# A change to a kernel

A Trainium2 kernel in raw Bass. Each change is traced through the code before it is run; then its result is given, and at the end why.

## The inputs

From the reference program:

~~~python
kernel_name = 'mk_gnn_preln_d1_gnn_r64_0878eb'
_drawn_inputs = setup_inputs
def setup_inputs(seed: int=0):
    np.random.seed(seed)
    _w = jnp.asarray
    def _rec_inputs():
        import jax
        import jax.numpy as jnp
        _gk = jax.random.key(seed)
        x = -0.000202 + 1 * jax.random.normal(jax.random.fold_in(_gk, 1), (100000, 64), jnp.float32)
        src = jax.random.randint(jax.random.fold_in(_gk, 2), (25000,), 0, 100000, jnp.int32)
        dst = jax.random.randint(jax.random.fold_in(_gk, 3), (25000,), 0, 100000, jnp.int32)
        _o = jnp.argsort(dst, stable=True)
        src = src[_o]
        dst = dst[_o]
        edge_attr_32 = 0.000189758 + 1.00013 * jax.random.normal(jax.random.fold_in(_gk, 11), (25000, 32), jnp.float32)
        return (x, src, dst, edge_attr_32)
    x, src, dst, edge_attr_32 = _rec_inputs()
    def _L0_gnn_setup():
        import jax, jax.numpy as jnp
        import numpy as np
        N_NODES = 100000
        N_EDGES = 25000
        NODE_F = 64
        EDGE_F = 32
        BN_EPS = 1e-05
        key = jax.random.key(seed)
        ks = jax.random.split(key, 8)
        in_dim = 2 * NODE_F + EDGE_F
        scale = 1.0 / np.sqrt(in_dim)
        return {'node_attrs': jax.random.normal(ks[0], (N_NODES, NODE_F), jnp.float32), 'edge_index': jax.random.randint(ks[1], (2, N_EDGES), 0, N_NODES, jnp.int64), 'edge_attrs': jax.random.normal(ks[2], (N_EDGES, EDGE_F), jnp.float32), 'W_f': jax.random.normal(ks[3], (in_dim, NODE_F), jnp.float32) * scale, 'b_f': jnp.zeros((NODE_F,), jnp.float32), 'W_s': jax.random.normal(ks[4], (in_dim, NODE_F), jnp.float32) * scale, 'b_s': jnp.zeros((NODE_F,), jnp.float32), 'gamma': jnp.ones((NODE_F,), jnp.float32), 'beta': jnp.zeros((NODE_F,), jnp.float32)}
    _L0_gnn_all = _L0_gnn_setup()
    _L0_gnn_in = {k: v for k, v in _L0_gnn_all.items() if k in ('W_f', 'b_f', 'W_s', 'b_s', 'gamma', 'beta')}
    del _L0_gnn_all
    return {'x': x, 'src': src, 'dst': dst, 'edge_attr_32': edge_attr_32, 'L0_gnn_W_f': _L0_gnn_in['W_f'], 'L0_gnn_b_f': _L0_gnn_in['b_f'], 'L0_gnn_W_s': _L0_gnn_in['W_s'], 'L0_gnn_b_s': _L0_gnn_in['b_s'], 'L0_gnn_gamma': _L0_gnn_in['gamma'], 'L0_gnn_beta': _L0_gnn_in['beta']}
def setup_inputs(seed=0):
    import zlib
    import numpy as np
    out = dict(_drawn_inputs(seed))
    spreads = {'L0_gnn_b_f': (0.0, 0.8),
     'L0_gnn_b_s': (0.0, 0.8),
     'L0_gnn_gamma': (1.0, 0.2),
     'L0_gnn_beta': (0.0, 0.1)}
    factors = {}
    for name, (base, spread) in spreads.items():
        noise = np.random.default_rng([zlib.crc32(name.encode()), seed]).standard_normal(out[name].shape)
        drawn = base * np.exp(spread * noise) if base else spread * noise
        out[name] = jnp.asarray(drawn.astype(out[name].dtype))
    for name, factor in factors.items():
        out[name] = (out[name] * factor).astype(out[name].dtype)
    return out
~~~

## The kernel

This version passes the check below. Parts that the changes do not touch are left out, as marked.

~~~python
from contextlib import ExitStack
import concourse.bass as bass
from concourse import mybir
F32 = mybir.dt.float32
BF16 = mybir.dt.bfloat16
I32 = mybir.dt.int32
ALU = mybir.AluOpType
ACT = mybir.ActivationFunctionType
AX = mybir.AxisListType
P = 128
# ... lines 11 to 17 stand in the diff
E_COLS = EDGES // P
E_REST = EDGES - P * E_COLS
ALL_TILES = E_COLS + 1
GROUPS = ALL_TILES // TILES
LAST = GROUPS - 1
N_ROWS = NODES // P
N_REST = NODES - P * N_ROWS
LAST_ROWS = N_ROWS - BULK * LAST
UNROLL = 6
ITERS = LAST // UNROLL
SKEW = UNROLL - 1
STEPS = GROUPS + SKEW
# ... lines 30 to 39 stand in the diff
K_BLK = 32
BLOCKS = [(r, min(S_BLK, SPILL * BULK - r)) for r in range(0, SPILL * BULK, S_BLK)]
SPILLED_BLOCKS = len(BLOCKS)
BLOCKS += [(r, min(K_BLK, N_ROWS - r)) for r in range(SPILL * BULK, N_ROWS, K_BLK)]
NB = len(BLOCKS)
M_BUFS = 9
SQ_ROWS = 16
SQ_BUFS = 3
Y_ROWS = 32
BANK_ROWS = 8
SPLIT = 3
class Group:
    def __init__(self, it, off):
        self.it, self.off = it, off
    def back(self, n):
        return Group(self.it, self.off - n)
    @property
    def known(self):
        return isinstance(self.it, int)
    @property
    def n(self):
        return self.it * UNROLL + self.off
    def slot(self, ring):
        return self.off % ring
    def uses(self, ring):
        return self.it * (UNROLL // ring) + self.off // ring
    def exists(self):
        return not self.known or 0 <= self.n < GROUPS
    def nodes(self):
        return not self.known or SKEW <= self.n < STEPS
    @property
    def first_row(self):
        return 0 if self.exists() else GATHERED
    @property
    def end_row(self):
        return ROWS if self.nodes() else GATHERED
def wait_group(eng, sem, g, per=1):
    if not g.known or g.n >= 0:
        eng.wait_ge(sem, per * (g.n + 1) if per > 1 else g.n + 1)
def in_steps(g):
    return not g.known or 0 <= g.n < STEPS
def run_groups(eng, step, extra):
    for u in range(UNROLL):
        step(Group(0, u))
    with eng.Fori(1, ITERS) as it:
        for u in range(UNROLL):
            step(Group(it, u))
    for u in range(GROUPS - LAST + extra):
        step(Group(ITERS, u))
def build(nc, x, src, dst, ea, w_f, b_f, w_s, b_s, gamma, beta, out, msgs, y_spill):
    x_rows = x[0:P * N_ROWS, :].rearrange("(p r) f -> p r f", p=P)
    ea_tiles = ea[0:P * E_COLS, :].rearrange("(p t) f -> p t f", p=P)
    m_rows = msgs[0:P * N_ROWS, :].rearrange("(p r) f -> p r f", p=P)
    out_rows = out[0:P * N_ROWS, :].rearrange("(p r) f -> p r f", p=P)
    with ExitStack() as outer:
        def sem(name):
            return outer.enter_context(nc.semaphore(name))
        def keep(name, shape, dt=F32):
            return outer.enter_context(nc.sbuf_tensor(name, shape, dt))
        y_kept = keep("y_kept", [P, KEPT_ROWS, F])
        ones = keep("ones", [P, P])
        ident = keep("ident", [P, P])
        eps_col = keep("eps_col", [P, 1])
        one_col = keep("one_col", [P, 1])
        msg_sum = keep("msg_sum", [P, F])
        stage_one(nc, sem, x, src, dst, ea, w_f, b_f, w_s, b_s, msgs, y_spill,
                  x_rows, ea_tiles, m_rows, y_kept, ones, ident, eps_col, one_col, msg_sum)
        stage_two(nc, sem, msgs, y_spill, gamma, beta, out, m_rows, out_rows,
                  y_kept, ones, ident, eps_col, msg_sum)
def stage_one(nc, sem, x, src, dst, ea, w_f, b_f, w_s, b_s, msgs, y_spill,
              x_rows, ea_tiles, m_rows, y_kept, ones, ident, eps_col, one_col, msg_sum):
    with ExitStack() as ctx:
        def sb(name, shape, dt=F32):
            return ctx.enter_context(nc.sbuf_tensor(name, shape, dt))
        def ps(name, shape):
            return ctx.enter_context(nc.psum_tensor(name, shape, F32))
        ids = sb("ids", [P, 2, ALL_TILES], I32)
        src_f = sb("src_f", [P, ALL_TILES])
# ... lines 118 to 124 stand in the diff
        b_row = sb("b_row", [1, TILES, 2 * F])
        own = sb("own", [P, UNROLL, TILES])
        gidx = sb("gidx", [P, UNROLL, 2, TILES], I32)
        xg = sb("xg", [P, SLOTS, ROWS, F])
        eas = sb("eas", [P, SLOTS, TILES, EF])
# ... lines 130 to 134 left out
        row_rstd = sb("row_rstd", [P, ROWS])
        z_t = sb("z_t", [P, TILES, P])
        ea_t = sb("ea_t", [P, P])
        spl = sb("spl", [P, TILES, 2 * F])
# ... lines 139 to 146 stand in the diff
        comb = sb("comb", [P, UNROLL, TILES, F])
        ps_z = ps("ps_z", [P, TILES, P])
        ps_e = ps("ps_e", [P, P])
# ... lines 150 to 156 stand in the diff
        w_cleared = sem("w_cleared")
        masks_set = sem("masks_set")
        masks_made = sem("masks_made")
        consts = sem("consts")
        prep = sem("prep")
        zeros_set = sem("zeros_set")
        table_zeroed = sem("table_zeroed")
        x_loaded = [sem(f"x_loaded{i}") for i in range(SLOTS)]
        ea_loaded = [sem(f"ea_loaded{i}") for i in range(SLOTS)]
        gathered = [sem(f"gathered{i}") for i in range(SLOTS)]
# ... lines 167 to 184 left out
        spl_done = sem("spl_done")
        soft_done = sem("soft_done")
        gate_done = sem("gate_done")
# ... lines 188 to 194 stand in the diff
        moved_done = sem("moved_done")
        target_done = sem("target_done")
        accumulated = sem("accumulated")
        slots_free = sem("slots_free")
# ... lines 199 to 203 left out
        def _(sp):
            for c, v in enumerate((src, dst)):
                sp.dma_start(ids[:, c, 0:E_COLS],
                             v[0:P * E_COLS].rearrange("(p t) -> p t", p=P)).then_inc(ids_loaded, 16)
                sp.dma_start(ids[0:E_REST, c, E_COLS:ALL_TILES],
                             v[P * E_COLS:EDGES].rearrange("(p t) -> p t", t=1)).then_inc(ids_loaded, 16)
                sp.dma_start(ids[E_REST:P, c, E_COLS:ALL_TILES],
                             v[0:P - E_REST].rearrange("(p t) -> p t", t=1)).then_inc(ids_loaded, 16)
            def load_nodes(g):
                slot = g.slot(SLOTS)
                wait_group(sp, y_done, g.back(SLOTS))
                if g.known and g.n == STEPS - 1:
                    sp.dma_start(xg[:, slot, GATHERED:GATHERED + LAST_ROWS, :],
                                 x_rows[:, BULK * LAST:N_ROWS, :]).then_inc(x_loaded[slot], 16)
                    sp.dma_start(xg[0:N_REST, slot, GATHERED + LAST_ROWS, :],
                                 x[P * N_ROWS:NODES, :]).then_inc(x_loaded[slot], 16)
                else:
                    sp.dma_start(xg[:, slot, GATHERED:ROWS, :],
                                 x_rows[:, bass.ds((g.n - SKEW) * BULK, BULK), :]).then_inc(x_loaded[slot], 16)
            def load_edges(g):
                slot = g.slot(SLOTS)
                wait_group(sp, ea_turned, g.back(SLOTS))
                if g.known and g.n == LAST:
                    sp.dma_start(eas[:, slot, 0:TILES - 1, :],
                                 ea_tiles[:, E_COLS - TILES + 1:E_COLS, :]).then_inc(ea_loaded[slot], 16)
                    sp.dma_start(eas[0:E_REST, slot, TILES - 1, :],
                                 ea[P * E_COLS:EDGES, :]).then_inc(ea_loaded[slot], 16)
                    sp.dma_start(eas[E_REST:P, slot, TILES - 1, :],
                                 ea[0:P - E_REST, :]).then_inc(ea_loaded[slot], 16)
# ... lines 233 to 235 left out
            def load(g):
                if g.nodes():
                    load_nodes(g)
                if g.exists():
                    load_edges(g)
# ... lines 241 to 295 stand in the diff
                step(Group(ITERS, u))
            pool.wait_ge(accumulated, 16 * ALL_TILES)
        @block.vector
        def _(dve):
            dve.memset(zeros[:, :], 0.0).then_inc(zeros_set, 1)
            dve.memset(w_e[:, :, :], 0.0).then_inc(w_cleared, 1)
            dve.wait_ge(ids_loaded, 96)
            dve.tensor_copy(gidx[:, 0, :, :], ids[:, :, 0:TILES]).then_inc(staged, 1)
            dve.memset(ones[:, :], 1.0)
# ... lines 305 to 316 stand in the diff
            dve.tensor_tensor(small[:, 3:4], src_f[:, E_COLS:ALL_TILES], small[:, 2:3],
                              ALU.subtract).then_inc(prep, 1)
            dve.wait_ge(prep, 3)
            dve.tensor_scalar(src_f[:, E_COLS:ALL_TILES], small[:, 3:4], small[:, 1:2], small[:, 2:3],
                              ALU.mult, ALU.add).then_inc(prep, 1)
            dve.wait_ge(prep, 4)
            dve.tensor_copy(own[:, 0, :], src_f[:, 0:TILES]).then_inc(own_staged, 1)
            def stage_indices(g):
                dve.tensor_copy(gidx[:, g.slot(UNROLL), :, :],
                                ids[:, :, bass.ds(g.n * TILES, TILES)]).then_inc(staged, 1)
                wait_group(dve, target_done, g.back(UNROLL))
                dve.tensor_copy(own[:, g.slot(UNROLL), :],
                                src_f[:, bass.ds(g.n * TILES, TILES)]).then_inc(own_staged, 1)
            def sums(g):
                slot, rows = g.slot(SLOTS), slice(g.first_row, g.end_row)
                if g.exists():
                    dve.wait_ge(gathered[slot], 16 * GATHERED * g.uses(SLOTS) + 16 * GATHERED)
                if g.nodes():
                    extra = 16 * (X_LAST - 1) if g.known and g.n == STEPS - 1 else 0
                    dve.wait_ge(x_loaded[slot], 16 * (g.uses(SLOTS) - len(range(slot, SKEW, SLOTS))) + 16 + extra)
                wait_group(dve, centred, g.back(1))
                dve.tensor_reduce(row_sum[:, rows], xg[:, slot, rows, :], AX.X, ALU.add).then_inc(summed, 1)
            def centre(g):
                wait_group(dve, summed, g)
                if g.back(2).exists():
                    wait_group(dve, z_turned, g.back(2))
                wait_group(dve, y_done, g.back(2))
                rows = slice(g.first_row, g.end_row)
                dve.scalar_tensor_tensor(
                    out=xc[:, g.slot(2), rows, :],
                    in0=row_sum[:, rows].unsqueeze(2).to_broadcast([P, g.end_row - g.first_row, F]),
                    scalar=-1.0 / F, in1=xg[:, g.slot(SLOTS), rows, :], op0=ALU.mult, op1=ALU.add,
                ).then_inc(centred, 1)
            def sum_squares(g):
                wait_group(dve, squared, g)
# ... lines 352 to 384 stand in the diff
                wait_group(dve, msg_done, g.back(1))
                wait_group(dve, gate_done, g.back(1))
                dve.scalar_tensor_tensor(out=soft[:, :, :], in0=ps_v[g.slot(2)][:, :, :], scalar=0.0, in1=spl[:, :, :],
                                         op0=ALU.max, op1=ALU.add).then_inc(soft_done, 1)
            def normalise(g):
                wait_group(dve, rstd_done, g)
                rows = slice(g.first_row, g.end_row)
                h = xc[:, g.slot(2), rows, :]
                dve.scalar_tensor_tensor(out=h, in0=h, scalar=0.0,
                                         in1=row_rstd[:, rows].unsqueeze(2)
                                         .to_broadcast([P, g.end_row - g.first_row, F]),
                                         op0=ALU.max, op1=ALU.mult).then_inc(h_done, 1)
            def residual(g, spill):
                if not g.nodes():
                    dve.sem_inc(y_done, 1)
# ... lines 400 to 404 left out
                dve.tensor_tensor(y_kept[:, bass.ds(row, BULK), :], xc[:, g.slot(2), GATHERED:ROWS, :],
                                  xg[:, g.slot(SLOTS), GATHERED:ROWS, :], ALU.add).then_inc(y_done, 1)
            def message(g):
                wait_group(dve, gate_done, g)
                wait_group(dve, comb_done, g.back(1))
                dve.tensor_tensor(msg[:, :, :], gate[:, :, :], soft[:, :, F:2 * F], ALU.mult).then_inc(msg_done, 1)
            def step(g, spill):
                if g.back(3).exists():
                    message(g.back(3))
                if g.back(-1).exists():
                    stage_indices(g.back(-1))
                if in_steps(g.back(1)):
                    sum_squares(g.back(1))
                if in_steps(g):
                    sums(g)
                    centre(g)
                if in_steps(g.back(1)):
# ... lines 422 to 428 stand in the diff
            step(Group(0, 0), True)
            dve.wait_ge(w_loaded, 16 * (4 + 2 * TILES + 2 * TILES))
            dve.tensor_scalar(w_z[:, 0:F], w_z[:, 0:F], -1.0, None, ALU.mult)
            dve.tensor_scalar(w_e[:, :, 0:F], w_e[:, :, 0:F], -1.0, None, ALU.mult)
            dve.tensor_scalar(b_row[:, :, 0:F], b_row[:, :, 0:F], -1.0, None, ALU.mult).then_inc(prep, 1)
            for u in range(1, UNROLL):
                step(Group(0, u), True)
            first_kept = (SPILL + 1 + SKEW) // UNROLL
            with dve.Fori(1, first_kept) as it:
                for u in range(UNROLL):
                    step(Group(it, u), True)
            with dve.Fori(first_kept, ITERS) as it:
                for u in range(UNROLL):
                    step(Group(it, u), False)
            for u in range(STEPS - LAST + 1):
                step(Group(ITERS, u), False)
        @block.scalar
        def _(act):
            act.preload_act_table_set("natural_log_exp_and_others")
            act.wait_ge(zeros_set, 1)
            whole = N_ROWS // BULK * BULK
            def zero_table(u):
                n = whole // ZERO_PARTS
                act.dma_start(m_rows[:, u * n:(u + 1) * n, :].rearrange("p (n r) f -> p n (r f)", r=BULK),
                              zeros[:, :].unsqueeze(1).to_broadcast([P, n // BULK, BULK * F])
                              ).then_inc(table_zeroed, 16)
                if u == ZERO_PARTS - 1:
# ... lines 456 to 464 stand in the diff
                wait_group(act, ssq_done, g.back(1))
                rows = slice(g.first_row, g.end_row)
                act.activation(sq[:, rows, :], xc[:, g.slot(2), rows, :], ACT.Square).then_inc(squared, 1)
            def rstd(g):
                wait_group(act, ssq_done, g)
                wait_group(act, rstd_done, g.back(1))
                rows = slice(g.first_row, g.end_row)
                act.activation(row_lnv[:, rows], row_ssq[:, rows], ACT.Ln, bias=eps_col[:, 0:1],
                               scale=1.0 / F).then_inc(lnv_done, 1)
                wait_group(act, lnv_done, g)
                wait_group(act, h_done, g.back(1))
                act.activation(row_rstd[:, rows], row_lnv[:, rows], ACT.Exp, scale=-0.5).then_inc(rstd_done, 1)
            def gates(g):
                wait_group(act, soft_done, g)
                wait_group(act, msg_done, g.back(1))
                act.activation(gate[:, :, :], soft[:, :, 0:F], ACT.Exp, scale=-1.0).then_inc(gate_done, 1)
# ... lines 481 to 486 left out
            def softplus_log(g):
                wait_group(act, v_done, g)
                wait_group(act, soft_done, g.back(1))
                act.activation(spl[:, :, :], ps_v[g.slot(2)][:, :, :], ACT.Abs).then_inc(spl_steps, 1)
                act.wait_ge(spl_steps, 2 * g.n + 1)
# ... lines 492 to 500 stand in the diff
                row = (g.n - SKEW) * BULK
                act.dma_start(y_spill[:, bass.ds(row, BULK), :],
                              y_kept[:, bass.ds(row, BULK), :]).then_inc(spilled, 16)
            def step(g, spills):
                if in_steps(g.back(1)):
                    rstd(g.back(1))
                if g.back(2).exists():
                    softplus_log(g.back(2))
                if in_steps(g):
                    square(g)
                if g.back(1).exists():
                    copy_turned(g.back(1))
                if g.back(2).exists():
# ... lines 514 to 519 stand in the diff
                zero_table(u)
            act.wait_ge(w_cleared, 1)
            for c, (w, b) in enumerate(((w_f, b_f), (w_s, b_s))):
                cols = slice(c * F, (c + 1) * F)
                act.dma_start(w_z[0:F, cols], w[0:F, :]).then_inc(w_loaded, 16)
                act.dma_start(w_z[F:2 * F, cols], w[F:2 * F, :]).then_inc(w_loaded, 16)
                for j in range(TILES):
                    act.dma_start(w_e[j * EF:(j + 1) * EF, j, cols], w[2 * F:2 * F + EF, :]).then_inc(w_loaded, 16)
                    act.dma_start(b_row[0:1, j, cols], b.rearrange("(a f) -> a f", a=1)).then_inc(w_loaded, 16)
            for u in range(UNROLL):
                for k in range(ZERO_AHEAD + 2 * u, min(ZERO_AHEAD + 2 * u + 2, ZERO_PARTS)):
                    zero_table(k)
                step(Group(0, u), True)
            first_kept = (SPILL + 1 + SKEW) // UNROLL
            with act.Fori(1, first_kept) as it:
                for u in range(UNROLL):
                    step(Group(it, u), True)
            with act.Fori(first_kept, ITERS) as it:
                for u in range(UNROLL):
                    step(Group(it, u), False)
            for u in range(STEPS - LAST + 1):
                step(Group(ITERS, u), False)
# ... lines 542 to 544 left out
        def _(pe):
            pe.wait_ge(masks_made, 2)
            pe.wait_ge(consts, 1)
            pe.wait_ge(prep, 5)
            pe.matmul(ps_sum[:, :], zeros[:, 0:P], zeros[:, 0:F], start=True, stop=True,
                      skip_group_check=True).then_inc(sum_started, 1)
            def turn_edges(g):
                extra = 16 * (EA_LAST - 1) if g.known and g.n == LAST else 0
                pe.wait_ge(ea_loaded[g.slot(SLOTS)], 16 * g.uses(SLOTS) + 16 + extra)
                wait_group(pe, ea_copied, g.back(1))
                pe.transpose(ps_e[:, :], eas[:, g.slot(SLOTS), :, :].rearrange("p t f -> p (t f)"),
# ... lines 556 to 561 stand in the diff
                                    ident[:, :], start=True, stop=True)
                ins.then_inc(src_spread, 1)
            def turn_z(g):
                wait_group(pe, h_done, g)
                wait_group(pe, z_copied, g.back(1))
                for j in range(TILES):
                    ins = pe.transpose(ps_z[:, j, :],
                                       xc[:, g.slot(2), 2 * j:2 * j + 2, :].rearrange("p c f -> p (c f)"),
                                       ident[:, :])
                ins.then_inc(z_turned, 1)
            def products(g):
# ... lines 573 to 576 left out
                pe.matmul(v[:, :, :].rearrange("p t f -> p (t f)"), ones[0:1, :],
                          b_row[0:1, :, :].rearrange("p t f -> p (t f)"), start=True, stop=True)
                for j in range(TILES):
                    pe.matmul(v[:, j, :], ea_t[:, :], w_e[:, j, :], start=False, stop=True,
                              skip_group_check=True)
                    ins = pe.matmul(v[:, j, :], z_t[:, j, :], w_z[:, :], start=False, stop=True,
# ... lines 583 to 603 stand in the diff
                    ins = pe.matmul(ps_sum[:, :], w[:, :], msg[:, j, :], start=False, stop=True, skip_group_check=True)
                ins.then_inc(comb_done, 1)
            def step(g):
                if g.back(3).exists():
                    combine(g.back(3))
                if g.back(1).exists():
                    turn_edges(g.back(1))
                    turn_z(g.back(1))
                    products(g.back(1))
                    spread_sources(g.back(1))
            run_groups(pe, step, 3)
def stage_two(nc, sem, msgs, y_spill, gamma, beta, out, m_rows, out_rows, y_kept, ones, ident, eps_col, msg_sum):
    with ExitStack() as ctx:
        def sb(name, shape, dt=F32):
            return ctx.enter_context(nc.sbuf_tensor(name, shape, dt))
        m_buf = sb("m_buf", [P, M_BUFS, max(n for _, n in BLOCKS), F])
        m_rest = sb("m_rest", [N_REST, F])
# ... lines 621 to 626 left out
        var = sb("var", [P, F])
        lnv = sb("lnv", [P, F])
        scale = sb("scale", [P, F])
# ... lines 630 to 636 stand in the diff
        ps_tot = ps_all[:, SQ_BUFS * SQ_ROWS, :]
        ps_y = [ps_all[:, i * Y_ROWS:(i + 1) * Y_ROWS, :] for i in range(2)]
        m_loaded = [sem(f"m_loaded{i}") for i in range(M_BUFS)]
# ... lines 640 to 653 left out
        split_done = sem("split_done")
# ... lines 655 to 657 left out
        rest_done = sem("rest_done")
# ... lines 659 to 664 left out
        rest_row = (LAST - SPILL) * BULK + LAST_ROWS
# ... lines 666 to 673 left out
        def y_of(b):
            r0, n = BLOCKS[b]
            if b >= SPILLED_BLOCKS:
                return y_kept[:, r0 - SPILL * BULK:r0 - SPILL * BULK + n, :]
            return y_kept[:, b * S_BLK:b * S_BLK + n, :]
        takes = {}
        for b in range(SPILLED_BLOCKS):
            lo, hi = b * S_BLK, b * S_BLK + BLOCKS[b][1]
            over = [i for i, k in enumerate(order) if k >= SPILLED_BLOCKS
                    and BLOCKS[k][0] - SPILL * BULK < hi and BLOCKS[k][0] - SPILL * BULK + BLOCKS[k][1] > lo]
            takes[b] = max(over)
# ... lines 685 to 690 left out
        def _(sp):
# ... lines 692 to 695 left out
            sp.dma_start(m_rest[:, :], msgs[P * N_ROWS:NODES, :]).then_inc(rest_loaded, 16)
            sp.dma_start(gam[:, :], gamma.rearrange("(a f) -> a f", a=1).to_broadcast([P, F])).then_inc(affine_loaded, 16)
            sp.dma_start(bet[:, :], beta.rearrange("(a f) -> a f", a=1).to_broadcast([P, F])).then_inc(affine_loaded, 16)
            for i in range(M_BUFS, NB):
                b = order[i]
                r0, n = BLOCKS[b]
                if b < SPILLED_BLOCKS:
                    sp.wait_ge(y_summed, sums_of(takes[b]))
                    sp.dma_start(y_of(b), y_spill[:, r0:r0 + n, :]).then_inc(y_loaded[b], 16)
# ... lines 705 to 707 left out
        def _(act):
            for k, (b, r, n) in enumerate(parts):
# ... lines 710 to 713 left out
                ins = act.activation(ps_sq[k % SQ_BUFS][:, 0:n, :], m_buf[:, b % M_BUFS, r:r + n, :], ACT.Square)
                ins.then_inc(part_squared, 1)
                if r + n == BLOCKS[b][1]:
                    act.wait_ge(part_squared, k + 1)
                    act.sem_inc(block_squared, 1)
            act.wait_ge(rest_loaded, 16)
            act.wait_ge(part_added, len(parts) - SQ_BUFS + 1)
            act.activation(ps_sq[len(parts) % SQ_BUFS][0:N_REST, 0, :], m_rest[:, :], ACT.Square).then_inc(part_squared, 1)
            act.wait_ge(var_ready, 1)
            act.activation(lnv[:, :], var[:, :], ACT.Ln, bias=eps_col[:, 0:1]).then_inc(ln_ready, 1)
            act.wait_ge(ln_ready, 1)
            act.activation(var[:, :], lnv[:, :], ACT.Exp, scale=-0.5).then_inc(rstd_ready, 1)
# ... lines 726 to 729 left out
            act.wait_ge(rest_done, 3)
            act.dma_start(out[P * N_ROWS:NODES, :], m_rest[:, :]).then_inc(rest_stored, 16)
            for k in range(M_BUFS):
                last = max(i for i in range(NB) if buf_of(i) == k)
                act.wait_ge(stored[k], 16 * stores_of(last))
            act.wait_ge(rest_stored, 16)
        @block.tensor
# ... lines 737 to 743 stand in the diff
                    pe.wait_ge(y_loaded[b], 16)
                if k >= 2:
# ... lines 746 to 759 stand in the diff
                dve.wait_ge(part_squared, k + 1)
                if k:
                    dve.wait_ge(part_added, k)
                dve.tensor_tensor(sq_acc[:, 0:n, :], sq_acc[:, 0:n, :], ps_sq[k % SQ_BUFS][:, 0:n, :],
                                  ALU.add).then_inc(part_added, 1)
# ... lines 765 to 767 left out
            dve.tensor_tensor(sq_acc[0:N_REST, 0, :], sq_acc[0:N_REST, 0, :], ps_sq[k % SQ_BUFS][0:N_REST, 0, :],
                              ALU.add).then_inc(part_added, 1)
            dve.wait_ge(part_added, k + 1)
            dve.tensor_reduce(sq_row[:, :], sq_acc[:, :, :].rearrange("p r f -> p f r"), AX.X,
                              ALU.add).then_inc(acc_reduced, 1)
            dve.tensor_scalar(mean[:, :], msg_sum[:, :], 1.0 / NODES, None, ALU.mult).then_inc(chain, 1)
            dve.wait_ge(chain, 1)
            dve.tensor_tensor(mean2[:, :], mean[:, :], mean[:, :], ALU.mult).then_inc(chain, 1)
            dve.wait_ge(chain, 2)
            dve.wait_ge(total_ready, 1)
            dve.scalar_tensor_tensor(out=var[:, :], in0=ps_tot, scalar=1.0 / NODES, in1=mean2[:, :],
                                     op0=ALU.mult, op1=ALU.subtract).then_inc(var_ready, 1)
            dve.wait_ge(rstd_ready, 1)
            dve.wait_ge(affine_loaded, 32)
            dve.tensor_tensor(scale[:, :], var[:, :], gam[:, :], ALU.mult).then_inc(chain, 1)
            dve.wait_ge(chain, 3)
            dve.tensor_tensor(mean2[:, :], mean[:, :], scale[:, :], ALU.mult).then_inc(chain, 1)
# ... lines 785 to 791 stand in the diff
                if k < SPLIT - 1:
# ... lines 793 to 814 stand in the diff
                m = m_buf[:, buf_of(i), 0:n, :]
                dve.wait_ge(m_loaded[buf_of(i)], 16 * loads_of(i))
                dve.tensor_tensor(m, m, scale[:, :].unsqueeze(1).to_broadcast([P, n, F]), ALU.mult).then_inc(scaled, 1)
                dve.wait_ge(scaled, i + 1)
                while k < len(y_parts) and y_parts[k][0] == i:
                    _, r, w = y_parts[k]
                    dve.wait_ge(y_summed, k + 1)
# ... lines 822 to 827 stand in the diff
    import numpy as _np
    import concourse.bacc as _bacc
    from concourse.bass_utils import run_bass_kernel_spmd as _run
# ... lines 831 to 836 left out
    out = nc.dram_tensor("out_dram", (NODES, F), F32, kind="ExternalOutput").ap()
    msgs = nc.dram_tensor("msgs_dram", (NODES + DUMP, F), F32, kind="Internal").ap()
    y_spill = nc.dram_tensor("y_spill_dram", (P, SPILL * BULK, F), F32, kind="Internal").ap()
    build(nc, *args, out, msgs, y_spill)
    r = _run(nc, [arrays], core_ids=[0])
    return r.results[0]["out_dram"]
~~~

## The check

Each version is built for the chip and then run in the instruction-level simulator with its race detector on. The run must end, and the outputs must be finite and agree with the reference within bounds. A version can fail by a data race, a semaphore race, a deadlock, NaN or inf, wrong values, a read of memory that it has not written, or a refusal by the build. The simulator fills memory that was never written with NaN and refuses most reads of bytes that still belong to an earlier tile.

## Change 1, to the kernel above

~~~diff
--- before.py
+++ after.py
@@ -11,7 +11,6 @@
 NODES, EDGES, F, EF = 100000, 25000, 64, 32
 EPS = 1e-5
 TILES = 4
-PAIRS = TILES // 2
 GATHERED = 2 * TILES
 BULK = 16
 ROWS = GATHERED + BULK
@@ -30,10 +29,10 @@
 SLOTS = 3
 SPILL = 18
 KEPT_ROWS = (GROUPS - SPILL) * BULK
-ACC_LAG = 5
+ACC_LAG = 8
 ZERO_PARTS = 12
 ZERO_AHEAD = 3
-DUMP = 3 * P
+DUMP = (TILES + 1) * P
 assert ALL_TILES == TILES * GROUPS and ITERS * UNROLL == LAST and UNROLL % SLOTS == 0
 assert 0 < LAST_ROWS < BULK
 S_BLK = 32
@@ -118,7 +117,7 @@
         dump_row = sb("dump_row", [P, TILES])
         small = sb("small", [P, 4])
         real = sb("real", [P, P])
-        earlier = sb("earlier", [P, P])
+        upto = sb("upto", [P, P])
         zeros = sb("zeros", [P, BULK * F])
         w_z = sb("w_z", [P, 2 * F])
         w_e = sb("w_e", [P, TILES, 2 * F])
@@ -139,8 +138,11 @@
         soft = sb("soft", [P, TILES, 2 * F])
         gate = sb("gate", [P, TILES, F])
         msg = sb("msg", [P, TILES, F])
-        same = sb("same", [P, PAIRS, 2, 2 * P])
-        before = sb("before", [P, PAIRS, 2, P])
+        same = sb("same", [P, TILES, TILES, P])
+        not_later = sb("not_later", [P, TILES, P])
+        matches = sb("matches", [P, TILES])
+        no_later = sb("no_later", [P, TILES])
+        later = sb("later", [P, TILES])
         gap = sb("gap", [P, TILES])
         moved = sb("moved", [P, TILES])
         target = sb("target", [P, UNROLL, TILES], I32)
@@ -150,7 +152,6 @@
         ps_v = [ps(f"ps_v{i}", [P, TILES, 2 * F]) for i in range(2)]
         ps_src = ps("ps_src", [P, TILES, P])
         ps_c = ps("ps_c", [P, TILES, F])
-        ps_n = ps("ps_n", [P, TILES])
         ps_sum = ps("ps_sum", [P, F])
         ids_loaded = sem("ids_loaded")
         w_loaded = sem("w_loaded")
@@ -188,7 +189,9 @@
         msg_done = sem("msg_done")
         src_spread = sem("src_spread")
         same_done = sem("same_done")
-        before_done = sem("before_done")
+        same_steps = sem("same_steps")
+        not_later_done = sem("not_later_done")
+        later_done = sem("later_done")
         comb_done = sem("comb_done")
         comb_copied = sem("comb_copied")
         gap_done = sem("gap_done")
@@ -241,55 +244,45 @@
             run_groups(sp, load, SKEW)
         @block.gpsimd
         def _(pool):
-            pool.sem_inc(slots_free, PAIRS * UNROLL - 1)
+            pool.sem_inc(slots_free, UNROLL - 1)
             pool.memset(ident[:, :], 0.0).then_inc(masks_set, 1)
-            pool.memset(earlier[:, :], 1.0).then_inc(masks_set, 1)
+            pool.memset(upto[:, :], 1.0).then_inc(masks_set, 1)
             pool.wait_ge(masks_set, 2)
             pool.affine_select(out=ident[:, :], in_=ident[:, :], compare_op=ALU.not_equal, fill=1.0,
                                base=0, pattern=[[-1, P]], channel_multiplier=1).then_inc(masks_made, 1)
-            pool.affine_select(out=earlier[:, :], in_=earlier[:, :], compare_op=ALU.is_gt, fill=0.0,
-                               base=0, pattern=[[1, P]], channel_multiplier=-1).then_inc(masks_made, 1)
-            def gather(g, q):
-                s = g.slot(SLOTS)
-                for j in (2 * q, 2 * q + 1):
+            pool.affine_select(out=upto[:, :], in_=upto[:, :], compare_op=ALU.is_ge, fill=0.0,
+                               base=0, pattern=[[-1, P]], channel_multiplier=1).then_inc(masks_made, 1)
+            def gather(g):
+                slot = g.slot(SLOTS)
+                for j in range(TILES):
                     for c in range(2):
                         pool.indirect_dma_start(
-                            xg[:, s, 2 * j + c, :], None, x,
+                            xg[:, slot, 2 * j + c, :], None, x,
                             bass.IndirectOffsetOnAxis(ap=gidx[:, g.slot(UNROLL), c, j:j + 1], axis=0),
-                        ).then_inc(gathered[s], 16)
-            def accumulate(g, q):
-                if g.known:
-                    pairs = g.n * PAIRS + q
-                    if pairs:
-                        pool.wait_ge(accumulated, 32 * pairs)
-                else:
-                    pool.wait_ge(accumulated, 32 * PAIRS * g.n + 32 * q)
+                        ).then_inc(gathered[slot], 16)
+            def accumulate(g):
+                wait_group(pool, comb_copied, g)
+                wait_group(pool, target_done, g)
+                wait_group(pool, accumulated, g.back(1), 16 * TILES)
                 pool.sem_inc(slots_free, 1)
-                for j in (2 * q, 2 * q + 1):
+                for j in range(TILES):
                     pool.indirect_dma_start(
                         msgs, bass.IndirectOffsetOnAxis(ap=target[:, g.slot(UNROLL), j:j + 1], axis=0),
                         comb[:, g.slot(UNROLL), j, :], None, compute_op=ALU.add,
                     ).then_inc(accumulated, 16)
             def step(g):
-                old = g.back(ACC_LAG)
-                if g.known and g.n == ACC_LAG:
-                    pool.wait_ge(table_zeroed, 16 * (ZERO_PARTS + 2))
                 if not g.known or g.n < GROUPS:
                     wait_group(pool, staged, g)
                     wait_group(pool, centred, g.back(SLOTS))
                     pool.sem_inc(gathers_begun, 1)
-                    gather(g, 0)
-                if old.exists():
-                    wait_group(pool, comb_copied, old)
-                    wait_group(pool, target_done, old)
-                    accumulate(old, 0)
-                if not g.known or g.n < GROUPS:
-                    gather(g, 1)
-                if old.exists():
-                    accumulate(old, 1)
-            for u in range(UNROLL):
-                step(Group(0, u))
-            with pool.Fori(1, ITERS) as it:
+                    gather(g)
+                if g.known and g.n == ACC_LAG:
+                    pool.wait_ge(table_zeroed, 16 * (ZERO_PARTS + 2))
+                if g.back(ACC_LAG).exists():
+                    accumulate(g.back(ACC_LAG))
+            for u in range(2 * UNROLL):
+                step(Group(u // UNROLL, u % UNROLL))
+            with pool.Fori(2, ITERS) as it:
                 for u in range(UNROLL):
                     step(Group(it, u))
             for u in range(1 + ACC_LAG):
@@ -305,12 +298,12 @@
             dve.memset(one_col[:, :], 1.0)
             dve.memset(eps_col[:, :], EPS).then_inc(consts, 1)
             dve.wait_ge(masks_made, 2)
-            dve.tensor_reduce(small[:, 0:1], earlier[:, :], AX.X, ALU.add).then_inc(prep, 1)
+            dve.tensor_reduce(small[:, 0:1], upto[:, :], AX.X, ALU.add).then_inc(prep, 1)
             dve.wait_ge(prep, 1)
             for j in range(TILES):
-                dve.tensor_scalar(dump_row[:, j:j + 1], small[:, 0:1], float(NODES + P * (j % 2)), None, ALU.add)
-            dve.tensor_scalar(small[:, 1:2], small[:, 0:1], float(P - 1 - E_REST) + 0.5, None, ALU.is_gt)
-            dve.tensor_scalar(small[:, 2:3], small[:, 0:1], float(NODES + 2 * P), None, ALU.add)
+                dve.tensor_scalar(dump_row[:, j:j + 1], small[:, 0:1], float(NODES + P * j - 1), None, ALU.add)
+            dve.tensor_scalar(small[:, 1:2], small[:, 0:1], float(E_REST) + 0.5, None, ALU.is_lt)
+            dve.tensor_scalar(small[:, 2:3], small[:, 0:1], float(NODES + TILES * P - 1), None, ALU.add)
             dve.tensor_copy(src_f[:, :], ids[:, 0, :]).then_inc(prep, 1)
             dve.wait_ge(prep, 2)
             dve.tensor_scalar(real[:, :], ones[:, :], small[:, 1:2], None, ALU.mult)
@@ -352,33 +345,28 @@
                 wait_group(dve, lnv_done, g.back(1))
                 rows = slice(g.first_row, g.end_row)
                 dve.tensor_reduce(row_ssq[:, rows], sq[:, rows, :], AX.X, ALU.add).then_inc(ssq_done, 1)
-            def same_source(g):
+            def count_not_later(g):
                 wait_group(dve, src_spread, g)
-                wait_group(dve, comb_done, g.back(1))
-                cols = own[:, g.slot(UNROLL), :].rearrange("p (q b) -> p q b", q=PAIRS)
-                for q in range(PAIRS):
-                    ins = dve.tensor_tensor(
-                        same[:, q, :, :],
-                        ps_src[:, 2 * q:2 * q + 2, :].rearrange("p a i -> p (a i)").unsqueeze(1)
-                        .to_broadcast([P, 2, 2 * P]),
-                        cols[:, q, :].unsqueeze(2).to_broadcast([P, 2, 2 * P]), ALU.is_equal)
-                ins.then_inc(same_done, 1)
+                wait_group(dve, later_done, g.back(1))
+                for b in range(TILES):
+                    ins = dve.scalar_tensor_tensor(
+                        out=not_later[:, b, :], in0=ps_src[:, b, :], scalar=own[:, g.slot(UNROLL), b:b + 1],
+                        in1=upto[:, :], op0=ALU.is_equal, op1=ALU.mult, accum_out=no_later[:, b:b + 1])
+                ins.then_inc(not_later_done, 1)
+            def targets(g):
+                rows = own[:, g.slot(UNROLL), :]
                 wait_group(dve, same_done, g)
-                for a in range(2):
-                    ins = dve.tensor_tensor(before[:, :, a, :], same[:, :, a, a * P:(a + 1) * P],
-                                            earlier[:, :].unsqueeze(1).to_broadcast([P, PAIRS, P]), ALU.mult)
-                ins.then_inc(before_done, 1)
-            def targets(g):
-                wait_group(dve, comb_done, g)
-                rows = own[:, g.slot(UNROLL), :]
+                wait_group(dve, not_later_done, g)
+                dve.tensor_tensor(later[:, :], matches[:, :], no_later[:, :], ALU.subtract).then_inc(later_done, 1)
                 wait_group(dve, moved_done, g.back(1))
                 dve.tensor_tensor(gap[:, :], dump_row[:, :], rows, ALU.subtract).then_inc(gap_done, 1)
+                wait_group(dve, later_done, g)
                 wait_group(dve, gap_done, g)
                 wait_group(dve, target_done, g.back(1))
-                dve.scalar_tensor_tensor(out=moved[:, :], in0=ps_n[:, :], scalar=0.0, in1=gap[:, :],
+                dve.scalar_tensor_tensor(out=moved[:, :], in0=later[:, :], scalar=0.5, in1=gap[:, :],
                                          op0=ALU.is_gt, op1=ALU.mult).then_inc(moved_done, 1)
                 wait_group(dve, moved_done, g)
-                wait_group(dve, slots_free, g, PAIRS)
+                wait_group(dve, slots_free, g)
                 dve.tensor_tensor(target[:, g.slot(UNROLL), :], moved[:, :], rows, ALU.add).then_inc(target_done, 1)
             def softplus(g):
                 wait_group(dve, spl_done, g)
@@ -422,7 +410,7 @@
                     normalise(g.back(1))
                     residual(g.back(1), spill)
                 if g.back(2).exists():
-                    same_source(g.back(2))
+                    count_not_later(g.back(2))
                     softplus(g.back(2))
                 if g.back(3).exists():
                     targets(g.back(3))
@@ -456,9 +444,9 @@
                     act.dma_start(m_rows[:, whole:N_ROWS, :],
                                   zeros[:, 0:(N_ROWS - whole) * F].rearrange("p (r f) -> p r f", f=F)
                                   ).then_inc(table_zeroed, 16)
-                    over = (N_REST + DUMP) // 32
-                    act.dma_start(msgs[P * N_ROWS:NODES + DUMP, :].rearrange("(p r) f -> p (r f)", p=32),
-                                  zeros[0:32, 0:over * F]).then_inc(table_zeroed, 16)
+                    over = (N_REST + DUMP) // 96
+                    act.dma_start(msgs[P * N_ROWS:NODES + DUMP, :].rearrange("(p r) f -> p (r f)", p=96),
+                                  zeros[0:96, 0:over * F]).then_inc(table_zeroed, 16)
             act.wait_ge(consts, 1)
             def square(g):
                 wait_group(act, centred, g)
@@ -492,9 +480,22 @@
                 act.activation(spl[:, :, :], spl[:, :, :], ACT.Exp, scale=-1.0).then_inc(spl_steps, 1)
                 act.wait_ge(spl_steps, 2 * g.n + 2)
                 act.activation(spl[:, :, :], spl[:, :, :], ACT.Ln, bias=one_col[:, 0:1]).then_inc(spl_done, 1)
+            def same_source(g):
+                wait_group(act, src_spread, g)
+                wait_group(act, comb_done, g.back(1))
+                for b in range(TILES):
+                    ins = act.activation(same[:, b, b:TILES, :], ps_src[:, b:TILES, :], ACT.Abs, scale=-1.0,
+                                         bias=own[:, g.slot(UNROLL), b:b + 1])
+                ins.then_inc(same_steps, 1)
+                wait_group(act, same_steps, g)
+                wait_group(act, later_done, g.back(1))
+                for b in range(TILES):
+                    ins = act.activation(same[:, b, b:TILES, :], same[:, b, b:TILES, :], ACT.Relu, scale=-1.0,
+                                         bias=one_col[:, 0:1], accum_out=matches[:, b:b + 1])
+                ins.then_inc(same_done, 1)
             def copy_comb(g):
                 wait_group(act, comb_done, g)
-                wait_group(act, slots_free, g, PAIRS)
+                wait_group(act, slots_free, g)
                 act.activation(comb[:, g.slot(UNROLL), :, :], ps_c[:, :, :], ACT.Copy).then_inc(comb_copied, 1)
             def spill(g):
                 wait_group(act, y_done, g)
@@ -514,6 +515,8 @@
                     gates(g.back(2))
                 if g.back(3).exists():
                     copy_comb(g.back(3))
+                if g.back(2).exists():
+                    same_source(g.back(2))
                 if spills and g.back(1).nodes():
                     spill(g.back(1))
             for u in range(ZERO_AHEAD):
@@ -556,6 +559,7 @@
                              ident[:, :]).then_inc(ea_turned, 1)
             def spread_sources(g):
                 wait_group(pe, same_done, g.back(1))
+                wait_group(pe, not_later_done, g.back(1))
                 wait_group(pe, own_staged, g)
                 for j in range(TILES):
                     ins = pe.matmul(ps_src[:, j, :], own[:, g.slot(UNROLL), j:j + 1].to_broadcast([P, P]),
@@ -583,21 +587,12 @@
                                     skip_group_check=True)
                 ins.then_inc(v_done, 1)
             def combine(g):
-                wait_group(pe, before_done, g)
+                wait_group(pe, same_done, g)
                 wait_group(pe, msg_done, g)
                 wait_group(pe, comb_copied, g.back(1))
-                wait_group(pe, moved_done, g.back(1))
-                for q in range(PAIRS):
-                    for a in range(2):
-                        j = 2 * q + a
-                        for b in range(2):
-                            pe.matmul(ps_c[:, j, :], same[:, q, b, a * P:(a + 1) * P], msg[:, 2 * q + b, :],
-                                      start=(b == 0), stop=(b == 1))
-                        if a == 1:
-                            pe.matmul(ps_n[:, j:j + 1], same[:, q, 0, P:2 * P], ones[:, 0:1],
-                                      start=True, stop=False)
-                        pe.matmul(ps_n[:, j:j + 1], before[:, q, a, :], ones[:, 0:1],
-                                  start=(a == 0), stop=True)
+                for j in range(TILES):
+                    for b in range(j + 1):
+                        pe.matmul(ps_c[:, j, :], same[:, b, j, :], msg[:, b, :], start=(b == 0), stop=(b == j))
                 last = g.known and g.n == LAST
                 for j in range(TILES):
                     w = real if last and j == TILES - 1 else ones
@@ -630,7 +625,7 @@
         shift = sb("shift", [P, F])
         part = sb("part", [P, SPLIT, F], BF16)
         left = sb("left", [P, SPLIT, F])
-        shift_rows = sb("shift_rows", [P, BANK_ROWS, F], BF16)
+        shift_row = sb("shift_row", [P, F], BF16)
         ones_b = sb("ones_b", [SPLIT, P], BF16)
         ps_all = ctx.enter_context(nc.psum_tensor("ps_all", [P, 2 * Y_ROWS, F], F32))
         ps_sq = [ps_all[:, i * SQ_ROWS:(i + 1) * SQ_ROWS, :] for i in range(SQ_BUFS)]
@@ -737,7 +732,7 @@
         def _(pe):
             pe.wait_ge(acc_reduced, 1)
             pe.matmul(ps_tot, ones[:, :], sq_row[:, :], start=True, stop=True).then_inc(total_ready, 1)
-            pe.wait_ge(split_done, SPLIT + 1)
+            pe.wait_ge(split_done, SPLIT)
             for k, (i, r, n) in enumerate(y_parts):
                 b = order[i]
                 if b < SPILLED_BLOCKS:
@@ -746,14 +741,15 @@
                     pe.wait_ge(added, k - 1)
                 for c in range(0, n, BANK_ROWS):
                     w = min(BANK_ROWS, n - c)
-                    to = ps_y[k % 2][:, c:c + w, :].rearrange("p r f -> p (r f)")
-                    pe.matmul(to, ident[:, :], y_of(b)[:, r + c:r + c + w, :].rearrange("p r f -> p (r f)"),
+                    to = ps_y[k % 2][:, c:c + w, :]
+                    pe.matmul(to, ident[:, :], y_of(b)[:, r + c:r + c + w, :],
                               start=True, stop=False)
-                    ins = pe.matmul(to, ones_b[:, :], shift_rows[0:SPLIT, 0:w, :].rearrange("p r f -> p (r f)"),
+                    ins = pe.matmul(to, ones_b[:, :], shift_row[0:SPLIT, :].unsqueeze(1).to_broadcast([SPLIT, w, F]),
                                     start=False, stop=True)
                 ins.then_inc(y_summed, 1)
         @block.vector
         def _(dve):
+            dve.memset(ones_b[:, :], 1.0)
             dve.memset(sq_acc[:, :, :], 0.0).then_inc(part_cleared, 1)
             dve.wait_ge(part_cleared, 1)
             for k, (b, r, n) in enumerate(parts):
@@ -785,7 +781,6 @@
             dve.wait_ge(chain, 4)
             dve.tensor_tensor(shift[:, :], bet[:, :], mean2[:, :], ALU.subtract).then_inc(shift_ready, 1)
             dve.wait_ge(shift_ready, 1)
-            dve.memset(ones_b[:, :], 1.0)
             for k in range(SPLIT):
                 dve.tensor_copy(part[:, k, :], shift[:, :] if k == 0 else left[:, k, :]).then_inc(chain, 1)
                 dve.wait_ge(chain, 5 + 2 * k)
@@ -793,22 +788,14 @@
                     dve.tensor_tensor(left[:, k + 1, :], shift[:, :] if k == 0 else left[:, k, :], part[:, k, :],
                                       ALU.subtract).then_inc(chain, 1)
                     dve.wait_ge(chain, 6 + 2 * k)
-            rows = shift_rows[:, :, :]
             for k in range(SPLIT):
-                own_part = part[:, k, :].unsqueeze(1).to_broadcast([P, BANK_ROWS, F])
                 if k == 0:
-                    ins = dve.tensor_scalar(rows, own_part, ident[:, k:k + 1], None, ALU.mult)
+                    ins = dve.tensor_scalar(shift_row[:, :], part[:, k, :], ident[:, k:k + 1], None, ALU.mult)
                 else:
-                    ins = dve.scalar_tensor_tensor(out=rows, in0=own_part, scalar=ident[:, k:k + 1], in1=rows,
-                                                   op0=ALU.mult, op1=ALU.add)
+                    ins = dve.scalar_tensor_tensor(out=shift_row[:, :], in0=part[:, k, :], scalar=ident[:, k:k + 1],
+                                                   in1=shift_row[:, :], op0=ALU.mult, op1=ALU.add)
                 ins.then_inc(split_done, 1)
                 dve.wait_ge(split_done, k + 1)
-            dve.sem_inc(split_done, 1)
-            dve.tensor_tensor(m_rest[:, :], m_rest[:, :], scale[0:N_REST, :], ALU.mult).then_inc(rest_done, 1)
-            dve.wait_ge(rest_done, 1)
-            dve.tensor_tensor(m_rest[:, :], m_rest[:, :], y_kept[0:N_REST, rest_row, :], ALU.add).then_inc(rest_done, 1)
-            dve.wait_ge(rest_done, 2)
-            dve.tensor_tensor(m_rest[:, :], m_rest[:, :], shift[0:N_REST, :], ALU.add).then_inc(rest_done, 1)
             k = 0
             for i, b in enumerate(order):
                 n = BLOCKS[b][1]
@@ -822,6 +809,11 @@
                     dve.tensor_tensor(m[:, r:r + w, :], m[:, r:r + w, :], ps_y[k % 2][:, 0:w, :],
                                       ALU.add).then_inc(added, 1)
                     k += 1
+            dve.tensor_tensor(m_rest[:, :], m_rest[:, :], scale[0:N_REST, :], ALU.mult).then_inc(rest_done, 1)
+            dve.wait_ge(rest_done, 1)
+            dve.tensor_tensor(m_rest[:, :], m_rest[:, :], y_kept[0:N_REST, rest_row, :], ALU.add).then_inc(rest_done, 1)
+            dve.wait_ge(rest_done, 2)
+            dve.tensor_tensor(m_rest[:, :], m_rest[:, :], shift[0:N_REST, :], ALU.add).then_inc(rest_done, 1)
 _INS = ["x", "src", "dst", "edge_attr_32", "L0_gnn_W_f", "L0_gnn_b_f", "L0_gnn_W_s", "L0_gnn_b_s",
         "L0_gnn_gamma", "L0_gnn_beta"]
 def kernel(**inputs):
~~~

### Trace

Step 1. Hunks in order.
- Constants: `PAIRS` goes, `ACC_LAG` 5→8, `DUMP` 384→640.
- SBUF: `earlier`→`upto`; `same` becomes [P,4,4,P]; `before` goes; `not_later`, `matches`, `no_later`, `later` are new.
- PSUM: `ps_n` goes.
- Semaphores: `before_done` goes; `same_steps`, `not_later_done`, `later_done` come.
- Pool: masks, whole-group gather and accumulate, `slots_free` start, peeling of two iterations.
- DVE preparation: `dump_row` and `small` formulas.
- DVE: `same_source` replaced by `count_not_later`; `targets` rewritten; call in `step`.
- ACT: table tail zeroed over 96 partitions; new `same_source`; `copy_comb` wait; call in `step`.
- PE: extra wait in `spread_sources`; `combine` over four tiles.
- Stage two: `shift_row` broadcast, `split_done` count, `ones_b` memset moved, `m_rest` arithmetic moved after the loop.

Step 2. Constants. EDGES=25000 gives E_COLS=195, E_REST=40, ALL_TILES=196, GROUPS=49, LAST=48, ITERS=8, STEPS=54, N_ROWS=781, N_REST=32. The tail has 32+640=672 rows = 96·7, so `over`=7 and `zeros[0:96, 0:448]` lies inside 1024 columns. The table is covered exactly.

Step 3. Masks. `upto` keeps 1 where p−i≥0, so its row sum is p+1. `dump_row` is NODES+128j+p, at most NODES+511. The padding row is NODES+512+p, at most NODES+639, inside DUMP. `small[:,1:2]` is p+1<40.5, so p≤39: exactly the 40 real edges.

Step 4. Does the new duplicate logic select one writer? `same[p,b,j,i]` is Relu(1−|own−src|), which is 1 on equal integers and 0 otherwise; ids below 2^24 are exact in fp32. `matches` for b counts tiles b..3, `no_later` counts i≤p in tile b, and their difference counts later occurrences. The last occurrence keeps its row, and `combine` sums b=0..j for it. Four scatters in flight therefore name distinct rows. The arithmetic agrees.

Step 5. Does ACT's read of `ps_src` meet DVE's read of the same bank? The Trainium skill's PSUM page says that even read against read by two engines on one bank and quadrant collides. DVE issues `count_not_later(g)` and then `softplus(g)`. ACT runs `gates(g)`, which has `wait_group(act, soft_done, g)`, before `same_source(g)` in its step. VectorE is strict FIFO, so the DVE read precedes the ACT read. PE's rewrite waits for both `same_done` and `not_later_done` of g−1. The bank is ordered.

Step 6. Reuse of the small buffers. `matches` is rewritten after `wait_group(act, later_done, g.back(1))`. `same` is rewritten after `comb_done` of g−1. `no_later` and `not_later` are rewritten in `count_not_later` after `wait_group(dve, later_done, g.back(1))`. These waits protect the data, but the last one sits on DVE, the queue that also increments `later_done`. Where is that increment in program order?

Step 7. The only printed increment of `later_done` is in `targets(g)`: `dve.tensor_tensor(later[:, :], ... ).then_inc(later_done, 1)`. The DVE step order, printed whole in the hunk, is:
- `if g.back(2).exists(): count_not_later(g.back(2)); softplus(g.back(2))`
- `if g.back(3).exists(): targets(g.back(3))`

So in step s the wait is for group s−3, and the increment for group s−3 comes later in the same step.

Step 8. First trips by hand.
- Step 0 and step 1: neither call exists.
- Step 2: `count_not_later(0)`; `g.back(1)` is Group(0,−1), known with n=−1, so `wait_group` emits nothing. `targets(-1)` does not exist.
- Step 3: `count_not_later(Group(0,1))` emits `wait_ge(later_done, 1)`. `later_done` is 0. Its first increment is in `targets(Group(0,0))`, which follows on the same queue.

DVE cannot pass this wait. Could another engine raise it? ACT only waits on `later_done`; pool and PE do not name it; no `sem_inc(later_done, ...)` is printed, and the name is new with this diff. A middle trip has the same shape: step 10 wants 8 while only targets 0..6 would have run, which is 7. The last group's trip, step 50, wants 48 with 47 reached.

Step 9. Consequence elsewhere. In step 3 ACT needs `soft_done` of group 1, which `softplus(1)` never gives. ACT's `same_source(0)` ran in step 2 without needing `later_done`, so PE can finish `combine(0)`; `spread_sources(2)` then waits for `not_later_done` of 1. Everything stops.

Step 10. Would a refusal by the build come first? `not_later` takes one PSUM input and one SBUF input, which is legal. Pool touches no PSUM. PSUM shrinks by `ps_n`. Stage one's SBUF grows by about 4 KiB: its printed tensors and the kept ones, with the unprinted ones sized from their use, total about 204,700 bytes against about 208 KiB, leaving about 8 KiB. Lines 130–134 are left out, so this total is approximate.

Step 11. Pool. Lag 8 with slots: `copy_comb(6)` wants `slots_free` 7, which is 5 plus `accumulate(0)` and `accumulate(1)`, reached at pool step 9; pool step 9 needs `staged` 10 from DVE step 8 and `centred` of 6. No cycle there. The tail runs n=48..56, accumulating 40..48. Group 8 is peeled, so the `table_zeroed` wait is met.

Step 12. Stage two. PE waits `split_done` 3, and `ones_b` is set earlier on DVE. `rest_row`=493 lies above the reloaded rows 0..287, so the later read of `y_kept` holds. Nothing fails there.

Step 13. Weighing. The numeric redesign and the shared PSUM read hold. The self-wait in step 3 of DVE is certain on every schedule and comes before any accumulation into the table. The forecast is a deadlock, with DVE waiting for `later_done` 1 ahead of the instruction that raises it.

Verdict before the run: it deadlocks (chance of passing: 3 in 100).

### Result

The version deadlocked.

~~~text
DeadlockException: Deadlock detected!
simulate(): machine quiescent with 9 timeline(s) still parked — deadlock:
  Core 0: DVE waits for an instruction of its own.
  The program has branches, so an instruction said to be still to come may never run.
  Core 0: DVE is stuck at I-1174 (TensorScalarPtr, kernel.py:352): later_done (Sem144) is 0 and must be >= 1. DVE I-1184 (TensorTensor, kernel.py:360) would add 1, but comes 7 instructions after this wait, on the same engine; 18 more instructions would add to it.
  Core 0: ACT is stuck at I-2412 (EventSemaphore, just before kernel.py:468): soft_done (Sem137) is 1 and must be >= 2. DVE I-1181 (TensorScalarPtr, kernel.py:375) would add 1, but comes 5 instructions after I-1174, where DVE is stuck; 17 more instructions would add to it.
  Core 0: PL is stuck at I-355 (EventSemaphore, just before kernel.py:259): staged (Sem118) is 5 and must be >= 6. DVE I-1195 (TensorCopy, kernel.py:318) would add 1, but comes 15 instructions after I-1174, where DVE is stuck; 13 more instructions would add to it.
  Core 0: PE is stuck at I-3413 (EventSemaphore, just before kernel.py:565): same_done (Sem141) is 1 and must be >= 2. ACT I-2428 (Activation, kernel.py:493) would add 1, but comes 13 instructions after I-2412, where ACT is stuck; 17 more instructions would add to it.
  Core 0: SP is stuck at I-4864 (FusedReg
~~~

## Trying a fix

Steps 6 to 8 found it: DVE stops at `later_done` 0, wanted 1, in `count_not_later(1)`, seven instructions before the increment in `targets(0)`. The ACT, PL and PE lines are consequences; PE parks first on `same_done` 1 of 2. The SP line is cut. Calling `targets` first supplies the order.

~~~diff
--- before.py
+++ after.py
@@ -410,9 +410,9 @@
                     normalise(g.back(1))
                     residual(g.back(1), spill)
+                if g.back(3).exists():
+                    targets(g.back(3))
                 if g.back(2).exists():
                     count_not_later(g.back(2))
                     softplus(g.back(2))
-                if g.back(3).exists():
-                    targets(g.back(3))
             step(Group(0, 0), True)
             dve.wait_ge(w_loaded, 16 * (4 + 2 * TILES + 2 * TILES))
~~~

`targets(g)` now raises `later_done` before `count_not_later` of the next group waits. Its `same_done` comes from the previous ACT step, and `slots_free` from pool step g+3, whose `staged` and `centred` counts come from earlier DVE steps, so no cycle appears. Count still precedes softplus, which keeps the bank order. No buffer or count changes. The unrun accumulator outputs, the approximate SBUF total and stage two could still hide a fault. Chance of passing: 85 in 100.

The patched version passed the check.

The run confirms that `targets` before `count_not_later` removes the deadlock, and the patched version passed; it was not run on a chip. The patch cures the fault. It gives up issuing `softplus(g.back(2))` ahead of the waits in `targets(g.back(3))`.

The forecast calls the accumulator outputs "unrun". The failing run had `same_done` at 1, so group 0 had already run the instructions with `accum_out`.

## Why change 1 failed

The queue order in the code decides the case, and the Trainium skill's TensorE page calls the VectorE queue strict FIFO: a wait cannot be met by an increment that stands behind it on the same queue.

Before the change, the DVE function in this place, the old `same_source(g)`, waited for `comb_done` of the previous group. PE raises that count in `combine`, so no later DVE call in the same step had to supply it. `later_done` moved the increment onto DVE itself, in a call placed after the wait.

After the repair the wait still keeps `no_later` from being overwritten before `targets` reads it. A chip would hang too in the failing version (not run).

The trace in hindsight. The forecast was right, by the true cause. Steps 7 and 8 decided it, and the later counts in step 8 also hold.

Step 7 is false where it says that the hunk prints the DVE step order whole: the hunk prints only the end of `step`, and the calls before it stand in the printed kernel. The order of the calls that it lists is right.

Step 9 is false where it says "`spread_sources(2)` then waits for `not_later_done` of 1". The line before it is `wait_group(pe, same_done, g.back(1))`, and the message has PE at `same_done` 1, needing 2.

Step 10's total of "about 204,700 bytes" rests on left-out lines; the patched version, with the same allocations, settles that the build accepts it. That version also settles steps 4, 11 and 12 for this check. Step 5's order of the two reads rests on the printed waits.

To carry over. When a change adds a wait whose increment comes from the same in-order engine, list that engine's calls in one step and confirm that the awaited group's increment is issued before the wait, starting with the first group for which the wait is emitted.
